# Expert second layer as one full 128-row matmul over a block-diagonal activation buffer that shares space with the stored tokens, with new expert order and scratch layout

A Trainium2 kernel in raw Bass for eight cores, reviewed for correctness before it was run.

## The reference

~~~python
import numpy as np
import jax
import jax.numpy as jnp
def _softmax(x, axis=-1):
    return jax.nn.softmax(x, axis=axis)
def _gelu(x):
    return jax.nn.gelu(x, approximate=True)
def _silu(x):
    return jax.nn.silu(x)
def _sigmoid(x):
    return jax.nn.sigmoid(x)
def _layernorm(x, axis=-1, eps=1e-5):
    m = jnp.mean(x, axis=axis, keepdims=True)
    v = jnp.var(x, axis=axis, keepdims=True)
    return (x - m) / jnp.sqrt(v + eps)
def _scatter_add(tgt, idx, src, axis=0):
    return tgt.at[idx].add(src)
def _segment_sum(src, seg, n):
    return jax.ops.segment_sum(src, seg, n)
kernel_name = 'mk_seq_postln_d1_jaxref_1024_3f1f4f'
def setup_inputs(seed: int = 0):
    np.random.seed(seed)
    _w = jnp.asarray
    def _L0_attn_setup():
        import jax, jax.numpy as jnp
        import numpy as np
        import math
        NUM_HEADS = 8
        EMB = 1024
        HEAD_DIM = 128
        B, T = (1, 4096)
        def sinusoidal_pe(T, d, dtype=jnp.float32):
            pos = jnp.arange(T, dtype=dtype)[:, None]
            inv_freq = jnp.exp(-math.log(10000.0) * jnp.arange(0, d, 2, dtype=dtype) / d)
            ang = pos * inv_freq[None, :]
            pe = jnp.zeros((T, d), dtype=dtype)
            pe = pe.at[:, 0::2].set(jnp.sin(ang))
            pe = pe.at[:, 1::2].set(jnp.cos(ang))
            return pe
        key = jax.random.key(seed)
        ks = jax.random.split(key, 6)
        s = lambda fan_in: 1.0 / math.sqrt(fan_in)
        x = jax.random.normal(ks[0], (B, T, EMB), dtype=jnp.float32)
        Wq = jax.random.normal(ks[1], (EMB, NUM_HEADS * HEAD_DIM), dtype=jnp.float32) * s(EMB)
        bq = jax.random.normal(ks[2], (NUM_HEADS * HEAD_DIM,), dtype=jnp.float32) * s(EMB)
        Wkv = jax.random.normal(ks[3], (EMB, 2 * HEAD_DIM), dtype=jnp.float32) * s(EMB)
        bkv = jax.random.normal(ks[4], (2 * HEAD_DIM,), dtype=jnp.float32) * s(EMB)
        Wo = jax.random.normal(ks[5], (NUM_HEADS * HEAD_DIM, EMB), dtype=jnp.float32) * s(NUM_HEADS * HEAD_DIM)
        return {'x': x, 'Wq': Wq, 'bq': bq, 'Wkv': Wkv, 'bkv': bkv, 'Wo': Wo}
    _L0_attn_in = _L0_attn_setup()
    def _L0_ffn_setup():
        import jax, jax.numpy as jnp
        import numpy as np
        DM, NEXPERTS, SETS, ESIZE = (1024, 32, 4, 32)
        B, S = (2, 8192)
        key = jax.random.key(seed)
        ks = jax.random.split(key, 7)
        sc = 0.02
        return {'x': jax.random.normal(ks[0], (B, S, DM), jnp.float32), 'Wc': jax.random.normal(ks[1], (DM, NEXPERTS, SETS), jnp.float32) * sc, 'bc': jax.random.normal(ks[2], (NEXPERTS, SETS), jnp.float32) * sc, 'W1': jax.random.normal(ks[3], (NEXPERTS, SETS, DM, ESIZE), jnp.float32) * sc, 'b1': jax.random.normal(ks[4], (NEXPERTS, SETS, ESIZE), jnp.float32) * sc, 'W2': jax.random.normal(ks[5], (NEXPERTS, SETS, DM, ESIZE), jnp.float32) * sc, 'b2': jax.random.normal(ks[6], (NEXPERTS, SETS, DM), jnp.float32) * sc}
    _L0_ffn_in = _L0_ffn_setup()
    _d = {
        "L0_attn_x": _L0_attn_in["x"],
        "L0_attn_Wq": _L0_attn_in["Wq"],
        "L0_attn_bq": _L0_attn_in["bq"],
        "L0_attn_Wkv": _L0_attn_in["Wkv"],
        "L0_attn_bkv": _L0_attn_in["bkv"],
        "L0_attn_Wo": _L0_attn_in["Wo"],
        "L0_ffn_Wc": _L0_ffn_in["Wc"],
        "L0_ffn_bc": _L0_ffn_in["bc"],
        "L0_ffn_W1": _L0_ffn_in["W1"],
        "L0_ffn_b1": _L0_ffn_in["b1"],
        "L0_ffn_W2": _L0_ffn_in["W2"],
        "L0_ffn_b2": _L0_ffn_in["b2"],
    }
    _x0 = _d["L0_attn_x"]
    _d["L0_attn_x"] = jax.random.normal(jax.random.fold_in(jax.random.key(seed), 1), (32, 2048, 1024), dtype=_x0.dtype)
    del _x0
    return _d
def reference(L0_attn_x, L0_attn_Wq, L0_attn_bq, L0_attn_Wkv, L0_attn_bkv, L0_attn_Wo, L0_ffn_Wc, L0_ffn_bc, L0_ffn_W1, L0_ffn_b1, L0_ffn_W2, L0_ffn_b2):
    def _L0_attn_ref(x, Wq, bq, Wkv, bkv, Wo):
        import jax, jax.numpy as jnp
        import numpy as np
        import math
        NUM_HEADS = 8
        EMB = 1024
        HEAD_DIM = 128
        B, T = (1, 4096)
        def sinusoidal_pe(T, d, dtype=jnp.float32):
            pos = jnp.arange(T, dtype=dtype)[:, None]
            inv_freq = jnp.exp(-math.log(10000.0) * jnp.arange(0, d, 2, dtype=dtype) / d)
            ang = pos * inv_freq[None, :]
            pe = jnp.zeros((T, d), dtype=dtype)
            pe = pe.at[:, 0::2].set(jnp.sin(ang))
            pe = pe.at[:, 1::2].set(jnp.cos(ang))
            return pe
        Bsz, Tlen, E = x.shape
        q = (x @ Wq + bq).reshape(Bsz, Tlen, NUM_HEADS, HEAD_DIM)
        kv = x @ Wkv + bkv
        k, v = (kv[..., :HEAD_DIM], kv[..., HEAD_DIM:])
        q = jnp.transpose(q, (0, 2, 1, 3))
        pe = sinusoidal_pe(Tlen, HEAD_DIM, x.dtype)
        q = q + pe[None, None, :, :]
        k = k + pe[None, :, :]
        scale = 1.0 / math.sqrt(HEAD_DIM)
        scores = jnp.einsum('bhqd,bkd->bhqk', q, k) * scale
        causal = jnp.tril(jnp.ones((Tlen, Tlen), dtype=bool))
        scores = jnp.where(causal[None, None, :, :], scores, jnp.finfo(scores.dtype).min)
        probs = jax.nn.softmax(scores, axis=-1)
        attn = jnp.einsum('bhqk,bkd->bhqd', probs, v)
        out = jnp.transpose(attn, (0, 2, 1, 3)).reshape(Bsz, Tlen, NUM_HEADS * HEAD_DIM)
        return out @ Wo
    def _L0_ffn_ref(x, Wc, bc, W1, b1, W2, b2):
        import jax, jax.numpy as jnp
        import numpy as np
        DM, NEXPERTS, SETS, ESIZE = (1024, 32, 4, 32)
        B, S = (2, 8192)
        b, s, d = x.shape
        g = Wc.shape[1]
        grouped = x.reshape(b, s // g, g, d)
        logits = jnp.einsum('bntd,des->bntes', grouped, Wc) + bc
        tie = jnp.linspace(0.0, 1e-06, g, dtype=x.dtype).reshape(-1, 1, 1)
        logits = logits + tie
        perm = (logits == jnp.max(logits, axis=-3, keepdims=True)).astype(x.dtype)
        permuted = jnp.einsum('bntd,bntes->bnesd', grouped, perm)
        inner = jax.nn.relu(jnp.einsum('bnesd,esdf->bnesf', permuted, W1) + b1)
        result_permuted = jnp.einsum('bnesf,esdf->bnesd', inner, W2) + b2
        result = jnp.einsum('bnesd,bntes->bntd', result_permuted, perm)
        return result.reshape(b, s, d)
    x = L0_attn_x
    x = _layernorm(x + _L0_attn_ref(x, L0_attn_Wq, L0_attn_bq, L0_attn_Wkv, L0_attn_bkv, L0_attn_Wo), axis=-1)
    x = _layernorm(x + _L0_ffn_ref(x, L0_ffn_Wc, L0_ffn_bc, L0_ffn_W1, L0_ffn_b1, L0_ffn_W2, L0_ffn_b2), axis=-1)
    return x
~~~

## The kernel before

This version passed the check below.

~~~python
import math
import numpy as np
import ml_dtypes
import concourse.bass as bass
import concourse.mybir as mybir
F32 = mybir.dt.float32
BF16 = mybir.dt.bfloat16
AF = mybir.ActivationFunctionType
ALU = mybir.AluOpType
AX = mybir.AxisListType
BF = ml_dtypes.bfloat16
KB = 1024
T, NSEQ, D, H, CH = 2048, 4, 1024, 8, 8
NT, NQB, NG = T // 128, T // 512, T // 32
NB = NSEQ * NQB
SCALE = 1.0 / math.sqrt(128.0)
CSHIFT = 12.0
EPS = 1e-5
ENGINES = ("sync", "gpsimd", "tensor", "vector", "scalar")
OWN = {"tensor": "sPE", "scalar": "sACT", "vector": "sDVE", "gpsimd": "sPOOL"}
class Prog:
    def __init__(self, nc):
        self.nc = nc
        self.streams = {e: [] for e in ENGINES}
        self.passed = {e: {} for e in ENGINES}
        self.count = {}
        self.sem = {}
        self.held = []
    def semaphore_of(self, name):
        if name not in self.sem:
            cm = self.nc.semaphore(name)
            self.sem[name] = cm.__enter__()
            self.held.append(cm)
            self.count[name] = 0
        return self.sem[name]
    def put(self, eng, build, after=(), sig=None, n=1):
        need = {}
        for tok in after:
            if tok is None:
                continue
            name, v = tok
            if v > self.passed[eng].get(name, 0):
                self.passed[eng][name] = v
                need.pop(name, None)
                need[name] = v
        tok = None
        if sig is not None:
            self.semaphore_of(sig)
            self.count[sig] += n
            tok = (sig, self.count[sig])
        self.streams[eng].append((build, list(need.items()), sig, n))
        return tok
    def pe(self, build, after=(), done=False):
        return self.put("tensor", build, after, "sPE" if done else None)
    def act(self, build, after=()):
        return self.put("scalar", build, after, "sACT")
    def dve(self, build, after=()):
        return self.put("vector", build, after, "sDVE")
    def pool(self, build, after=()):
        return self.put("gpsimd", build, after, "sPOOL")
    def dma(self, eng, out, in_, sig, after=()):
        return self.put(eng, lambda e: e.dma_start(out=out, in_=in_), after, sig, 16)
    def wait(self, eng, toks):
        self.put(eng, None, toks)
    def run(self, name, e):
        for build, need, sig, n in self.streams[name]:
            if build is None:
                for s, v in need:
                    e.wait_ge(self.sem[s], v)
                continue
            for s, v in need[:-1]:
                e.wait_ge(self.sem[s], v)
            i = build(e)
            if need:
                s, v = need[-1]
                i.wait_op(self.sem[s], v, "sem-ge")
            if sig is not None:
                i.then_inc(self.sem[sig], n)
def view(t, off, *dims):
    return bass.AP(t.tensor, t.offset + off, [[t.ap[0][0], 128]] + [list(d) for d in dims])
def build_nc():
    nc = bass.Bass("TRN2", target_bir_lowering=False)
    P = Prog(nc)
    def ext(name, shape, dt=F32):
        return nc.dram_tensor(name, shape, dt, kind="ExternalInput").ap()
    def internal(name, shape, dt):
        return nc.dram_tensor(name, shape, dt, kind="Internal").ap()
    dx = ext("x", [NSEQ, T, D])
    dxT = ext("xT", [NSEQ, D, T])
    dwq = ext("wq", [128, CH * 1024])
    dwkv = ext("wkv", [128, CH * 256])
    dwo = ext("wo", [128, CH * 1024])
    dwc = ext("wc", [128, CH * 128])
    dw1 = ext("w1", [8, 128, 4096])
    dw2 = ext("w2t", [16, 128, 2048])
    dbq = ext("bq", [128, CH])
    dbk = ext("bk", [128, 1])
    dbvb = ext("bvb", [128, 128])
    dbc = ext("bc", [128, 1])
    db1 = ext("b1", [128, 32])
    db2 = ext("b2", [128, 1024])
    dpe = ext("pe", [128, T])
    dtie = ext("tie", [128, 32])
    dident = ext("ident", [128, 128], BF16)
    dtri = ext("tri", [128, 128], BF16)
    dy = nc.dram_tensor("y", [NSEQ, T, D], F32, kind="ExternalOutput").ap()
    dx2 = internal("x2_scratch", [NSEQ, T, D], F32)
    drp = internal("rp_scratch", [128 * 64, D], BF16)
    cw1 = internal("cw1", [8, 128, 4096], BF16)
    cw2 = internal("cw2", [16, 128, 2048], BF16)
    o = [17 * KB]
    def at(name, shape, dtype, off):
        return nc.alloc_sbuf_tensor_at(name, shape, dtype, offset=off).ap()
    def take(n):
        r = o[0]
        o[0] = (o[0] + n + 31) & ~31
        return r
    def sb(name, cols, dtype):
        return at(name, [128, cols], dtype, take(cols * (4 if dtype == F32 else 2)))
    ident = sb("ident_s", 128, BF16)
    tri = sb("tri_s", 128, BF16)
    bq = sb("bq_s", CH, F32)
    bk = sb("bk_s", 1, F32)
    bvb = sb("bvb_s", 128, F32)
    bc = sb("bc_s", 1, F32)
    b1 = sb("b1_s", 32, F32)
    b2 = sb("b2_s", 1024, BF16)
    tie = sb("tie_s", 32, F32)
    mhalf = sb("mhalf", 1, F32)
    w_q = sb("w_q", CH * 1024, BF16)
    w_kv = sb("w_kv", CH * 256, BF16)
    w_o = sb("w_o", CH * 1024, BF16)
    w_c = sb("w_c", CH * 128, BF16)
    pe_s = sb("pe_s", 512, F32)
    xTb = sb("xTb", CH * 512, BF16)
    qT = [sb(f"qT{i}", 512, BF16) for i in range(10)]
    kT = [sb(f"kT{i}", 512, BF16) for i in range(5)]
    vS = [sb(f"vS{i}", 4 * 132, BF16) for i in range(5)]
    pr = [sb(f"pr{i}", 1024, BF16) for i in range(3)]
    pTn = [sb(f"pTn{i}", 512, BF16) for i in range(3)]
    atT = sb("atT", H * 512, BF16)
    xw = [sb(f"xw{i}", 1024, F32) for i in range(4)]
    x2T = [sb(f"x2T{i}", 512, BF16) for i in range(4)]
    lg = sb("lg", 512, F32)
    gm = sb("gm", 16, F32)
    rc = [sb(f"rc{i}", 2, F32) for i in range(2)]
    bst = [sb(f"bst{i}", 12, F32) for i in range(6)]
    bag = [sb(f"bag{i}", 2, F32) for i in range(6)]
    rsd = [sb(f"rsd{i}", 4, F32) for i in range(6)]
    x2b = sb("x2b", NT * 1024, BF16)
    pmT = [sb(f"pmT{i}", 512, BF16) for i in range(7)]
    pmt = sb("pmt", NT * 128, BF16)
    inr = sb("inr", 2048, BF16)
    U = take(48 * KB)
    assert o[0] <= 224 * KB - 256, o[0]
    rpn = [at(f"rpn{i}", [128, 4096], BF16, U + i * 8 * KB) for i in range(2)]
    w1s = [at(f"w1s{i}", [128, 4096], BF16, U + i * 8 * KB) for i in range(2)]
    rpe = [at(f"rpe{i}", [128, 4096], BF16, U + (2, 3, 0, 1)[i] * 8 * KB) for i in range(4)]
    gq = [at(f"gq{i}", [128, 8192], BF16, U + (1 + i) * 16 * KB) for i in range(2)]
    tmp = at("e1tmp", [128, 2048], F32, U + 16 * KB)
    w2s = [at(f"w2s{i}", [128, 2048], BF16, U + 32 * KB + i * 4 * KB) for i in range(2)]
    x2f = [at(f"x2f{i}", [128, 1024], F32, U + (40, 44, 32, 36)[i] * KB) for i in range(4)]
    S = [nc.alloc_psum_tensor(f"S{i}", [128, 1024], F32).ap() for i in range(2)]
    X = nc.alloc_psum_tensor("X", [128, 2048], F32).ap()
    PV = [X[:, 0:512], X[:, 512:1024]]
    MB = [X[:, 1024:1536], X[:, 1536:2048]]
    free = [None] * 8
    const_tok = {}
    def load(dst, src, key, eng="sync"):
        const_tok[key] = P.dma(eng, dst, src, "c_" + key)
    for dst, src, key in [(bq, dbq, "bq"), (bk, dbk, "bk"), (bvb, dbvb, "bvb"), (bc, dbc, "bc"), (b1, db1, "b1"),
                          (tie, dtie, "tie"), (ident, dident, "ident"), (tri, dtri, "tri")]:
        load(dst, src, key)
    P.pool(lambda e: e.memset(mhalf, -0.5))
    mhalf_tok = (OWN["gpsimd"], 1)
    ones_tok = None
    for i in range(5):
        ones_tok = P.dve(lambda e, i=i: e.memset(view(vS[i], 128, (132, 4)), 1.0))
    xT_tok, pe_tok, xw_tok = {}, {}, {}
    qkv_done = {}
    pe_free = {}
    def load_xT(n):
        s, qb = divmod(n, NQB)
        src = dxT[s].rearrange("(c p) t -> p c t", p=128)[:, :, qb * 512: qb * 512 + 512]
        xT_tok[n] = P.dma("gpsimd", xTb.rearrange("p (c t) -> p c t", c=CH), src, "d_xT", [qkv_done.get(n - 1)])
        pe_tok[n] = P.dma("sync", pe_s, dpe[:, qb * 512: qb * 512 + 512], "d_pe", [pe_free.get(n - 1)])
    load_xT(0)
    load(w_kv, dwkv, "wkv", "gpsimd")
    for i in range(4):
        load(view(w_q, i * 256, (1024, CH), (1, 256)),
             bass.AP(dwq.tensor, dwq.offset + i * 256, [[CH * 1024, 128], [1024, CH], [1, 256]]), f"wq{i}", "gpsimd")
    load(w_o, dwo, "wo", "gpsimd")
    load(w_c, dwc, "wc", "gpsimd")
    load(b2, db2, "b2", "gpsimd")
    cast1, cast2 = [None] * 8, [None] * 16
    def cast_piece(i, after):
        if i < 8:
            cast1[i] = P.dma("gpsimd", cw1[i], dw1[i], "d_cw1", [after])
        else:
            cast2[i - 8] = P.dma("gpsimd", cw2[i - 8], dw2[i - 8], "d_cw2", [after])
    ring = {"ids": [6, 7], "k": 0}
    def mbank():
        ids = ring["ids"]
        b = ids[ring["k"] % len(ids)]
        ring["k"] += 1
        ap = (S[b // 2][:, (b % 2) * 512: (b % 2) * 512 + 512] if b < 4 else X[:, (b - 4) * 512: (b - 4) * 512 + 512])
        return b, ap
    kv_tok = {}
    q_tok = {}
    qk_last = {}
    qk_over = set()
    def unit_q(n, h):
        b, ps = mbank()
        slot = qT[(8 * n + h) % 10]
        for c in range(CH):
            t = P.pe(lambda e, c=c: e.matmul(
                ps, w_q[:, c * 1024 + h * 128: c * 1024 + h * 128 + 128], xTb[:, c * 512: c * 512 + 512],
                start=(c == 0), stop=(c == CH - 1)),
                [xT_tok[n], const_tok[f"wq{h // 2}"], free[b]] if c == 0 else (), done=(c == CH - 1))
        before = divmod(8 * n + h - 10, 8)
        assert 8 * n + h < 10 or before in qk_over
        old = qk_last.get(before)
        free[b] = P.dve(lambda e: e.scalar_tensor_tensor(
            slot, ps, bq[:, h: h + 1], pe_s, ALU.add, ALU.add), [const_tok["bq"], pe_tok[n], old, t])
        q_tok[(n, h)] = free[b]
        qkv_done[n] = t
        pe_free[n] = free[b]
    def unit_k(n):
        b, ps = mbank()
        for c in range(CH):
            t = P.pe(lambda e, c=c: e.matmul(
                ps, w_kv[:, c * 256: c * 256 + 128], xTb[:, c * 512: c * 512 + 512],
                start=(c == 0), stop=(c == CH - 1)),
                [xT_tok[n], const_tok["wkv"], free[b]] if c == 0 else (), done=(c == CH - 1))
        free[b] = P.dve(lambda e: e.scalar_tensor_tensor(
            kT[n % 5], ps, bk, pe_s, ALU.add, ALU.add), [const_tok["bk"], pe_tok[n], t])
        kv_tok[n] = [free[b], None]
    def unit_v(n):
        b, ps = mbank()
        for t4 in range(4):
            for c in range(CH):
                t = P.pe(lambda e, c=c, t4=t4: e.matmul(
                    ps[:, t4 * 128: t4 * 128 + 128], xTb[:, c * 512 + t4 * 128: c * 512 + t4 * 128 + 128],
                    w_kv[:, c * 256 + 128: c * 256 + 256], start=(t4 == 0 and c == 0), stop=(c == CH - 1),
                    skip_group_check=True),
                    [xT_tok[n], const_tok["wkv"], free[b]] if t4 == 0 and c == 0 else (),
                    done=(t4 == 3 and c == CH - 1))
        free[b] = P.dve(lambda e: e.tensor_tensor(
            view(vS[n % 5], 0, (132, 4), (1, 128)), ps.rearrange("p (a b) -> p a b", a=4),
            view(bvb, 0, (0, 4), (1, 128)), ALU.add), [const_tok["bvb"], ones_tok, t])
        kv_tok[n][1] = free[b]
    pr_free = [None] * 3
    pv_tok = {"t": None}
    ptn_tok, ptn_free = {}, [None] * 3
    at_tok, at_free = {}, {}
    rc_free = [None, None]
    count = {"step": 0, "head": 0}
    def head_steps(qb):
        steps = [[(2 * p, 0, 0), (2 * p + 1, 0, 512)] for p in range(2 * qb)]
        k0 = 4 * qb
        steps.append([(k0, 0, 0), (k0 + 1, 128, 512)])
        steps.append([(k0 + 2, 256, 0), (k0 + 3, 384, 256)])
        return steps
    def emit_scores(n, h, tiles):
        s, qb = divmod(n, NQB)
        i = count["step"]
        count["step"] += 1
        sl, pl = i % 2, i % 3
        width = 0
        for kc, q0, col in tiles:
            slot = (4 * s + kc // 4) % 5
            w = 512 - q0
            width = max(width, col + w)
            bank = 2 * sl + col // 512
            t = P.pe(lambda e, kc=kc, q0=q0, col=col, w=w, slot=slot: e.matmul(
                S[sl][:, col: col + w], kT[slot][:, (kc % 4) * 128: (kc % 4) * 128 + 128],
                qT[(8 * n + h) % 10][:, q0: 512], start=True, stop=True, skip_group_check=True),
                [kv_tok[4 * s + kc // 4][0], q_tok[(n, h)], free[bank]], done=True)
        qk_last[(n, h)] = t
        if tiles[1][0] == 4 * qb + 3:
            qk_over.add((n, h))
        ex = P.act(lambda e: e.activation(
            out=pr[pl][:, 0: width], in_=S[sl][:, 0: width], func=AF.Exp, bias=-CSHIFT, scale=SCALE),
            [pr_free[pl], t])
        free[2 * sl] = ex
        free[2 * sl + 1] = ex
        ready = ex
        if tiles[0][0] >= 4 * qb:
            st = tiles[1][2]
            ready = P.dve(lambda e: e.tensor_tensor(
                view(pr[pl], 0, (st, 2), (1, 128)), view(pr[pl], 0, (st, 2), (1, 128)),
                view(tri, 0, (0, 2), (1, 128)), ALU.mult), [const_tok["tri"], ex])
        return (n, h, tiles, pl, ready)
    def emit_pv(job, first, last):
        n, h, tiles, pl, ready = job
        s = n // NQB
        for kc, q0, col in tiles:
            slot = (4 * s + kc // 4) % 5
            for sub in range(q0 // 128, 4):
                c0 = (sub % 2) * 132
                fin = last and kc == tiles[-1][0] and sub == 3
                end = (kc == tiles[-1][0] and sub == 3)
                t = P.pe(lambda e, kc=kc, q0=q0, col=col, sub=sub, c0=c0, slot=slot: e.matmul(
                    PV[sub // 2][:, c0: c0 + 129],
                    pr[pl][:, col + sub * 128 - q0: col + sub * 128 - q0 + 128],
                    vS[slot][:, (kc % 4) * 132: (kc % 4) * 132 + 129],
                    start=(first and kc == tiles[0][0] and sub % 2 == 0), stop=False, skip_group_check=True),
                    [kv_tok[4 * s + kc // 4][1], free[4 + sub // 2] if first else None, ready], done=end)
        pr_free[pl] = t
        pv_tok["t"] = t
        if last:
            emit_norm(n, h, t)
    def emit_norm(n, h, t):
        k = count["head"]
        count["head"] += 1
        slot = k % 3
        assert k < 3 or ptn_free[slot] is not None
        for hb in range(2):
            ra = P.dve(lambda e, hb=hb: e.reciprocal(rc[hb], view(PV[hb], 128, (132, 2))), [rc_free[hb], t])
            rc_free[hb] = P.dve(lambda e, hb=hb: e.tensor_tensor(
                view(pTn[slot], hb * 256, (128, 2), (1, 128)), view(PV[hb], 0, (132, 2), (1, 128)),
                view(rc[hb], 0, (1, 2), (0, 128)), ALU.mult), [ptn_free[slot], ra])
            free[4 + hb] = rc_free[hb]
        ptn_tok[(n, h)] = (slot, rc_free[1])
        ptn_free[slot] = None
        transposes.append((n, h, count["step"]))
    transposes = []
    def unit_t(n, h):
        slot, tok = ptn_tok[(n, h)]
        b, ps = mbank()
        pb = ps.bitcast(BF16)
        for sub in range(4):
            t = P.pe(lambda e, sub=sub: e.transpose(
                pb[:, sub * 128: sub * 128 + 128], pTn[slot][:, sub * 128: sub * 128 + 128], ident),
                [const_tok["ident"], free[b], tok], done=(sub == 3))
        ptn_free[slot] = t
        free[b] = P.dve(lambda e: e.tensor_copy(atT[:, h * 512: h * 512 + 512], pb[:, 0:512]), [at_free.get(n - 1), t])
        at_tok[(n, h)] = free[b]
    xw_free = [None] * 4
    spill_tok = {}
    x2b_tok = {}
    x2b_free = {}
    later = []
    soon = []
    def load_x(n, t4):
        s, qb = divmod(n, NQB)
        r0 = qb * 512 + t4 * 128
        xw_tok[(n, t4)] = P.dma("sync", xw[t4], dx[s, r0: r0 + 128, :], f"d_xw{t4}", [xw_free[t4]])
    def layer_norm(buf, stat, tok, half):
        t = P.dve(lambda e: e.bn_stats(bst[stat][:, half * 6: half * 6 + 6], buf[:, half * 512: half * 512 + 512]),
                  [tok] if half else [tok, stat_free[stat]])
        if half == 0:
            return t
        t = P.dve(lambda e: e.bn_aggr(bag[stat], bst[stat]), [t])
        t1 = P.pool(lambda e: e.tensor_scalar(
            rsd[stat][:, 0:1], bag[stat][:, 1:2], EPS, None, ALU.add), [t])
        t1 = P.pool(lambda e: e.tensor_tensor(
            rsd[stat][:, 1:2], rsd[stat][:, 0:1], mhalf, ALU.pow), [mhalf_tok, t1])
        t1 = P.pool(lambda e: e.tensor_tensor(
            rsd[stat][:, 2:3], bag[stat][:, 0:1], rsd[stat][:, 1:2], ALU.mult), [t1])
        t1 = P.pool(lambda e: e.tensor_scalar(
            rsd[stat][:, 3:4], rsd[stat][:, 2:3], -1.0, None, ALU.mult), [t1])
        return t1
    stat_free = [None] * 6
    def unit_wo(n, t4, half):
        s, qb = divmod(n, NQB)
        b, ps = mbank()
        for h in range(H):
            t = P.pe(lambda e, h=h: e.matmul(
                ps, atT[:, h * 512 + t4 * 128: h * 512 + t4 * 128 + 128],
                w_o[:, h * 1024 + half * 512: h * 1024 + half * 512 + 512], start=(h == 0), stop=(h == H - 1)),
                [const_tok["wo"], free[b], at_tok[(n, h)]] if h == 0 else [at_tok[(n, h)]], done=(h == H - 1))
        if t4 == 3 and half == 1:
            at_free[n] = t
        buf = xw[t4]
        free[b] = P.dve(lambda e: e.tensor_tensor(
            buf[:, half * 512: half * 512 + 512], buf[:, half * 512: half * 512 + 512], ps, ALU.add),
            [xw_tok[(n, t4)], t])
        t1 = layer_norm(buf, t4, free[b], half)
        if half == 0:
            return
        tt = qb * 4 + t4
        dst = x2b[:, tt * 1024: tt * 1024 + 1024]
        x2b_tok[(n, t4)] = P.pool(lambda e: e.tensor_scalar(
            dst, buf, rsd[t4][:, 1:2], rsd[t4][:, 3:4], ALU.mult, ALU.add), [x2b_free.get(s - 1), t1])
        t2 = P.pool(lambda e: e.tensor_scalar(
            buf, buf, rsd[t4][:, 1:2], rsd[t4][:, 3:4], ALU.mult, ALU.add), [x2b_tok[(n, t4)]])
        stat_free[t4] = t2
        spill_tok[(s, tt)] = P.dma("gpsimd", dx2[s, tt * 128: tt * 128 + 128, :], buf, f"d_sp{t4}", [t2])
        xw_free[t4] = spill_tok[(s, tt)]
        if n + 1 < NB:
            later.append((count["step"] + 8, lambda: load_x(n + 1, t4)))
    x2T_free = [None] * 4
    lg_free = {"t": None}
    pmT_tok, pmt_tok = {}, {}
    pmT_free = {}
    pmt_free = {}
    def gate_half(n, part):
        s, qb = divmod(n, NQB)
        copies = []
        def unit(ci):
            c = part * 4 + ci
            b, ps = mbank()
            pb = ps.bitcast(BF16)
            for t4 in range(4):
                tt = qb * 4 + t4
                t = P.pe(lambda e, t4=t4, tt=tt: e.transpose(
                    pb[:, t4 * 128: t4 * 128 + 128], x2b[:, tt * 1024 + c * 128: tt * 1024 + c * 128 + 128], ident),
                    [free[b], x2b_tok[(n, t4)]], done=(t4 == 3))
            free[b] = P.dve(lambda e: e.tensor_copy(x2T[ci], pb[:, 0:512]), [x2T_free[ci], t])
            copies.append(free[b])
        def logits():
            b, ps = mbank()
            for ci in range(4):
                c = part * 4 + ci
                t = P.pe(lambda e, c=c, ci=ci: e.matmul(
                    ps, w_c[:, c * 128: c * 128 + 128], x2T[ci], start=(ci == 0), stop=(ci == 3)),
                    [const_tok["wc"], free[b], copies[ci]] if ci == 0 else [copies[ci]], done=(ci == 3))
            for ci in range(4):
                x2T_free[ci] = t
            if part == 0:
                free[b] = P.dve(lambda e: e.tensor_tensor(
                    view(lg, 0, (32, 16), (1, 32)), view(ps, 0, (32, 16), (1, 32)),
                    view(tie, 0, (0, 16), (1, 32)), ALU.add), [const_tok["tie"], lg_free["t"], t])
                lg_free["t"] = free[b]
            else:
                free[b] = P.dve(lambda e: e.scalar_tensor_tensor(lg, ps, bc, lg, ALU.add, ALU.add),
                                [const_tok["bc"], lg_free["t"], t])
                t = P.dve(lambda e: e.tensor_reduce(gm, view(lg, 0, (32, 16), (1, 32)), AX.X, ALU.max), [free[b]])
                pmT_tok[n] = P.dve(lambda e: e.tensor_tensor(
                    view(pmT[n % 7], 0, (32, 16), (1, 32)), view(lg, 0, (32, 16), (1, 32)),
                    view(gm, 0, (1, 16), (0, 32)), ALU.is_equal), [pmT_free.get(n - 7), t])
                lg_free["t"] = pmT_tok[n]
        def perm():
            b, ps = mbank()
            pb = ps.bitcast(BF16)
            for t4 in range(4):
                t = P.pe(lambda e, t4=t4: e.transpose(
                    pb[:, t4 * 128: t4 * 128 + 128], pmT[n % 7][:, t4 * 128: t4 * 128 + 128], ident),
                    [free[b], pmT_tok[n]], done=(t4 == 3))
            free[b] = P.dve(lambda e: e.tensor_copy(
                pmt[:, qb * 512: qb * 512 + 512], pb[:, 0:512]), [pmt_free.get(s - 1), t])
            pmt_tok[n] = free[b]
        units = [lambda ci=ci: unit(ci) for ci in range(4)] + [logits]
        return units + ([perm] if part else [])
    def gate_units(n):
        return gate_half(n, 0) + gate_half(n, 1)
    w1_tok, w1_free = {}, [None, None]
    w2_tok, w2_free = {}, [None, None]
    rpn_free, rpe_free = [None, None], [None] * 4
    x2f_free = [None] * 4
    inr_tok, inr_free = {}, {}
    def load_w1(c):
        w1_tok[c] = P.dma("sync", w1s[c % 2], cw1[c], f"d_w1{c % 2}",
                          [cast1[7], rpe_free[2 + c % 2], w1_free[c % 2]])
    def e1_phase(s):
        ring_free = rpe_free + w2_free + x2f_free
        evac, e1_end = {}, {}
        def gather(c, k, pair):
            js = (2 * pair, 2 * pair + 1)
            done = {}
            for tl in range(4):
                tt = 4 * k + tl
                for j in js:
                    done[j] = P.pe(lambda e, j=j, tl=tl, tt=tt: e.matmul(
                        X[:, j * 512 + tl * 128: j * 512 + tl * 128 + 128],
                        x2b[j * 32: j * 32 + 32, tt * 1024 + c * 128: tt * 1024 + c * 128 + 128],
                        pmt[j * 32: j * 32 + 32, tt * 128: tt * 128 + 128],
                        start=(tl == 0), stop=True, tile_position=(32 * j, 0), skip_group_check=True),
                        [free[4 + j], pmt_tok[4 * s + k]], done=(tl == 3))
            if c == 7 and k == 3:
                x2b_free[s] = done[js[1]]
                pmt_free[s] = done[js[1]]
            return done
        def evacuate(c, k, done):
            for j, tok in done.items():
                def cast(e, j=j):
                    copy = e.copy if j % 2 == 0 else e.tensor_copy
                    return copy(view(gq[c % 2], j * 16 + 4 * k, (64, 128), (1, 4)),
                                view(X, j * 512, (1, 128), (128, 4)))
                before = ring_free if c < 2 else [e1_end[c - 2]]
                free[4 + j] = (P.act if j % 2 == 0 else P.dve)(cast, before + [tok])
                evac[(c, k, j)] = free[4 + j]
        def expert(c, r, part):
            for qq in range(4 * part, 4 * part + 4):
                for b in range(4):
                    q = r * 8 + qq
                    es = 8 * (q // 2) + 2 * b + q % 2
                    t = P.pe(lambda e, qq=qq, b=b, es=es: e.matmul(
                        S[r // 2][b * 32: b * 32 + 32, (r % 2) * 512 + qq * 64: (r % 2) * 512 + qq * 64 + 64],
                        w1s[c % 2][:, es * 32: es * 32 + 32], gq[c % 2][:, es * 64: es * 64 + 64],
                        start=(c == 0 and qq == 0), stop=(c == 7), tile_position=(0, 32 * b), skip_group_check=True),
                        [w1_tok[c], free[r] if c == 0 else None, evac[(c, 3, 2)], evac[(c, 3, 3)]],
                        done=(qq == 7 and b == 3))
            return t
        for i in range(64 + 9):
            if i < 64:
                c, k, part = i // 8, i % 8 // 2, i % 2
                got = gather(c, k, part)
            if i >= 9:
                c1, k1, part1 = (i - 9) // 8, (i - 9) % 8 // 2, (i - 9) % 2
                t = expert(c1, k1, part1)
                if k1 == 3 and part1 == 1:
                    e1_end[c1] = t
                    w1_free[c1 % 2] = t
                    if c1 + 2 < 8:
                        load_w1(c1 + 2)
                if c1 == 7 and part1 == 1:
                    v = P.dve(lambda e, k=k1: e.tensor_tensor(
                        view(tmp, k * 512, (64, 8), (1, 64)),
                        view(S[k // 2], (k % 2) * 512, (64, 8), (1, 64)),
                        view(b1, k * 8, (1, 8), (0, 64)), ALU.add),
                        [const_tok["b1"], e1_end[6], t])
                    free[k1] = v
                    inr_tok[(s, k1)] = P.act(lambda e, k=k1: e.activation(
                        out=inr[:, k * 512: k * 512 + 512], in_=tmp[:, k * 512: k * 512 + 512], func=AF.Relu),
                        [inr_free.get(s - 1), v])
            if i < 64:
                evacuate(c, k, got)
        done = inr_tok[(s, 3)]
        end = t
        w1_done[s] = end
        u_free[s] = [end, done]
        for i in range(2):
            load_w2(s, i)
    w1_done, u_free = {}, {}
    def load_w2(s, rr):
        w2_tok[(s, rr)] = P.dma("sync", w2s[rr % 2], cw2[rr], f"d_w2{rr % 2}",
                                [cast2[15], w2_free[rr % 2]] + u_free[s])
    rpn_evacs = {}
    rps_tok = {}
    rpe_tok, x2f_tok = {}, {}
    scat_done = {}
    def unit_e2(s, r, dh):
        b, ps = mbank()
        rr, rl, rt = r // 4, r % 4, r % 4
        for half in range(2):
            q = (r // 4) * 2 + half
            t = P.pe(lambda e, half=half, q=q: e.matmul(
                ps[half * 64: half * 64 + 64, :], inr[rt * 32: rt * 32 + 32, q * 64: q * 64 + 64],
                w2s[rr % 2][rt * 32: rt * 32 + 32, half * 1024 + dh * 512: half * 1024 + dh * 512 + 512],
                start=True, stop=True, tile_position=(32 * rt, 64 * half), skip_group_check=True),
                [w2_tok[(s, rr)], inr_tok[(s, q // 8)], free[b]], done=(half == 1))
        dst = rpn[rr % 2][:, rl * 1024 + dh * 512: rl * 1024 + dh * 512 + 512]
        wait = [w1_done[s], rpn_free[rr % 2], t]
        if dh == 0:
            free[b] = P.act(lambda e: e.copy(dst, ps), wait)
        else:
            free[b] = P.dve(lambda e: e.tensor_copy(dst, ps), wait)
        rpn_evacs[(rl, dh)] = free[b]
        if rl == 3 and dh == 1:
            w2_free[rr % 2] = t
            evs = [rpn_evacs[(a, hh)] for a in range(4) for hh in range(2)]
            if rr == 15:
                inr_free[s] = t
            def store():
                rps_tok[(s, rr)] = P.dma("scalar", bass.AP(drp.tensor, drp.offset + rr * 8 * 65536,
                                                         [[1024, 128], [131072, 4], [1, 1024]]),
                                         rpn[rr % 2].rearrange("p (a d) -> p a d", a=4), f"d_rps{rr % 2}",
                                         scat_done.get(s - 1, []) + evs)
                rpn_free[rr % 2] = rps_tok[(s, rr)]
                if rr == 15:
                    for tt in range(4):
                        load_rpe(s, tt)
                        load_x2f(s, tt)
            soon.append((count["step"] + 1, store))
            if rr + 2 < 16:
                load_w2(s, rr + 2)
    def load_rpe(s, tt):
        i = tt % 4
        rpe_tok[(s, tt)] = P.dma("sync", rpe[i].rearrange("p (j d) -> p j d", j=4),
                                 bass.AP(drp.tensor, drp.offset + tt * 1024, [[65536, 128], [16384, 4], [1, 1024]]),
                                 f"d_rpe{i}", [rps_tok[(s, 14)], rps_tok[(s, 15)], rpe_free[i]] + u_free[s])
    def load_x2f(s, tt):
        i = tt % 4
        x2f_tok[(s, tt)] = P.dma("sync", x2f[i], dx2[s, tt * 128: tt * 128 + 128, :], f"d_x2f{i}",
                                 [spill_tok[(s, tt)], x2f_free[i], w2_free[0], w2_free[1]] + u_free[s])
    y_tok = {}
    def unit_scatter(s, tt, dh):
        n = 4 * s + tt // 4
        pm = pmT[n % 7]
        c0 = (tt % 4) * 128
        b, ps = mbank()
        i = tt % 4
        P.pe(lambda e: e.matmul(ps, pm[:, c0: c0 + 128], b2[:, dh * 512: dh * 512 + 512], start=True, stop=False,
                                skip_group_check=True), [const_tok["b2"], pmT_tok[n], free[b]])
        for j in range(4):
            t = P.pe(lambda e, j=j: e.matmul(
                ps[j * 32: j * 32 + 32, :], pm[:, c0 + j * 32: c0 + j * 32 + 32],
                rpe[i][:, j * 1024 + dh * 512: j * 1024 + dh * 512 + 512], start=False, stop=True,
                tile_position=(0, 32 * j), skip_group_check=True), [rpe_tok[(s, tt)]], done=(j == 3))
        buf = x2f[i]
        free[b] = P.dve(lambda e: e.tensor_tensor(
            buf[:, dh * 512: dh * 512 + 512], buf[:, dh * 512: dh * 512 + 512], ps, ALU.add), [x2f_tok[(s, tt)], t])
        stat = 4 + tt % 2
        t1 = layer_norm(buf, stat, free[b], dh)
        if dh == 0:
            return
        if tt % 4 == 3:
            pmT_free[n] = t
        rpe_free[i] = t
        t2 = P.pool(lambda e: e.tensor_scalar(
            buf, buf, rsd[stat][:, 1:2], rsd[stat][:, 3:4], ALU.mult, ALU.add), [t1])
        stat_free[stat] = t2
        y_tok[(s, tt)] = P.dma("gpsimd", dy[s, tt * 128: tt * 128 + 128, :], buf, f"d_y{i}", [t2])
        x2f_free[i] = y_tok[(s, tt)]
        if tt + 4 < NT:
            load_rpe(s, tt + 4)
            later.append((count["step"] + 5, lambda: load_x2f(s, tt + 4)))
        else:
            scat_done[s] = [rpe_tok[(s, NT - 4 + a)] for a in range(4)]
    def spread(units, lo, hi):
        k = len(units)
        return [(lo + (hi - lo) * (i + 0.5) / k, u) for i, u in enumerate(units)]
    def flush(queue, step=None, keep=0):
        while len(queue) > keep and (step is None or queue[0][0] <= step):
            queue.pop(0)[1]()
    def attention(n):
        qb = n % NQB
        todo = []
        if n > 0:
            todo += spread([lambda t4=t4, hf=hf: unit_wo(n - 1, t4, hf) for t4 in range(4) for hf in range(2)],
                           0.02, 0.30 if qb == 0 else 0.14)
            todo += spread(gate_units(n - 1), 0.60 if qb == 0 else 0.45, 0.97 if qb == 0 else 0.75)
        if n + 1 < NB:
            todo += spread([lambda: unit_k(n + 1), lambda: unit_v(n + 1)]
                           + [lambda h=h: unit_q(n + 1, h) for h in range(8)], 0.2, 0.97)
        if n >= 5 and qb:
            s = n // NQB - 1
            second = [lambda r=r, dh=dh: unit_e2(s, r, dh) for r in range(64) for dh in range(2)]
            scatter = [lambda tt=tt, dh=dh: unit_scatter(s, tt, dh) for tt in range(NT) for dh in range(2)]
            if qb == 1:
                todo += spread(second[:80], 0.02, 0.97)
            elif qb == 2:
                todo += spread(second[80:], 0.02, 0.55) + spread(scatter[:6], 0.76, 0.97)
            else:
                todo += spread(scatter[6:], 0.02, 0.95)
        todo.sort(key=lambda a: a[0])
        per_head = head_steps(qb)
        steps = [(h, i) for h in range(H) for i in range(len(per_head))]
        wt = [0.55 if i == len(per_head) - 1 else 1.0 for h, i in steps]
        total = sum(wt)
        casts = [[], range(0, 8), range(8, 16), range(16, 24)][n] if n < 4 else []
        casts = [(len(steps) * (2 * i + 1) // 16, p) for i, p in enumerate(casts)]
        if n + 1 < NB:
            load_xT(n + 1)
        job = emit_scores(n, 0, per_head[0])
        run = 0.0
        for x, (h, i) in enumerate(steps):
            run += wt[x]
            nxt = None
            if x + 1 < len(steps):
                h2, i2 = steps[x + 1]
                nxt = emit_scores(n, h2, per_head[i2])
            frac = run / total if nxt else 2.0
            while x and transposes and transposes[0][0] < n:
                unit_t(*transposes.pop(0)[:2])
            while x and todo and todo[0][0] <= frac:
                todo.pop(0)[1]()
            if n == 0 or (n - 1) in at_free:
                while transposes and transposes[0][2] < count["step"] - 1:
                    unit_t(*transposes.pop(0)[:2])
            emit_pv(job, i == 0, i == len(per_head) - 1)
            job = nxt
            flush(soon, count["step"])
            flush(later, count["step"])
            if casts and casts[0][0] <= x:
                cast_piece(casts.pop(0)[1], pv_tok["t"])
    ring["ids"] = list(range(8))
    for t4 in range(4):
        load_x(0, t4)
    unit_k(0)
    unit_v(0)
    for h in range(8):
        unit_q(0, h)
    ring["ids"] = [6, 7]
    for n in range(NB):
        attention(n)
        if n >= 4 and n % NQB == 0:
            e1_phase(n // NQB - 1)
        if n >= 3 and n % NQB == 3:
            flush(soon)
            flush(later)
            load_w1(0)
            load_w1(1)
    s = NSEQ - 1
    ring["ids"] = list(range(8))
    while transposes:
        unit_t(*transposes.pop(0)[:2])
    for t4 in range(4):
        for hf in range(2):
            unit_wo(NB - 1, t4, hf)
    for u in gate_units(NB - 1):
        u()
    e1_phase(s)
    for r in range(64):
        for dh in range(2):
            unit_e2(s, r, dh)
        flush(soon)
    for tt in range(NT):
        for dh in range(2):
            unit_scatter(s, tt, dh)
        flush(later, keep=2 if tt + 4 < NT else 0)
    P.wait("sync", [(k, v) for k, v in P.count.items() if k.startswith("d_")])
    with nc.Block() as block:
        @block.sync
        def _(e):
            P.run("sync", e)
        @block.gpsimd
        def _(e):
            P.run("gpsimd", e)
        @block.tensor
        def _(e):
            P.run("tensor", e)
        @block.vector
        def _(e):
            P.run("vector", e)
        @block.scalar
        def _(e):
            P.run("scalar", e)
    for cm in P.held:
        cm.__exit__(None, None, None)
    return nc
def host_constants():
    pos = np.arange(T, dtype=np.float64)[:, None]
    inv_freq = np.exp(-math.log(10000.0) * np.arange(0, 128, 2, dtype=np.float64) / 128)
    ang = pos * inv_freq[None, :]
    pe = np.zeros((T, 128), dtype=np.float64)
    pe[:, 0::2] = np.sin(ang)
    pe[:, 1::2] = np.cos(ang)
    tie = np.broadcast_to(np.linspace(0.0, 1e-6, 32, dtype=np.float32), (128, 32)).copy()
    ident = np.eye(128, dtype=BF)
    tri = np.triu(np.ones((128, 128), dtype=np.float32)).astype(BF)
    return dict(pe=np.ascontiguousarray(pe.T).astype(np.float32), tie=tie, ident=ident, tri=tri)
def expert_of(q, b):
    return 8 * (q // 2) + 2 * b + q % 2
def host_weights(W):
    def chunks(w, cols):
        return np.ascontiguousarray(w.reshape(8, 128, cols).transpose(1, 0, 2)).reshape(128, 8 * cols).astype(np.float32)
    W1 = W["W1"].reshape(128, 8, 128, 32)
    w1 = np.ascontiguousarray(W1.transpose(1, 2, 0, 3)).reshape(8, 128, 4096).astype(np.float32)
    W2 = W["W2"].reshape(128, 1024, 32)
    w2 = np.zeros((16, 128, 2048), dtype=np.float32)
    b1f = W["b1"].reshape(128, 32)
    b1 = np.zeros((128, 32), dtype=np.float32)
    for q in range(32):
        for b in range(4):
            e = expert_of(q, b)
            w2[q // 2, b * 32:(b + 1) * 32, (q % 2) * 1024:(q % 2) * 1024 + 1024] = W2[e].T
            b1[b * 32:(b + 1) * 32, q] = b1f[e]
    return dict(wq=chunks(W["Wq"], 1024), wkv=chunks(W["Wkv"], 256), wo=chunks(W["Wo"], 1024),
                wc=chunks(W["Wc"].reshape(1024, 128), 128), w1=w1, w2t=w2,
                bq=np.ascontiguousarray(W["bq"].reshape(8, 128).T).astype(np.float32),
                bk=W["bkv"][:128].reshape(128, 1).astype(np.float32),
                bvb=np.broadcast_to(W["bkv"][128:], (128, 128)).copy().astype(np.float32),
                bc=W["bc"].reshape(128, 1).astype(np.float32), b1=b1,
                b2=W["b2"].reshape(128, 1024).astype(np.float32))
from concourse.bass_utils import run_bass_kernel_spmd
_NC_CACHE = [None]
def kernel(L0_attn_x, L0_attn_Wq, L0_attn_bq, L0_attn_Wkv, L0_attn_bkv, L0_attn_Wo,
           L0_ffn_Wc, L0_ffn_bc, L0_ffn_W1, L0_ffn_b1, L0_ffn_W2, L0_ffn_b2):
    x = np.ascontiguousarray(np.asarray(L0_attn_x, dtype=np.float32))
    n_cores = 8
    per = x.shape[0] // n_cores
    W = dict(Wq=np.asarray(L0_attn_Wq), bq=np.asarray(L0_attn_bq),
             Wkv=np.asarray(L0_attn_Wkv), bkv=np.asarray(L0_attn_bkv),
             Wo=np.asarray(L0_attn_Wo), Wc=np.asarray(L0_ffn_Wc),
             bc=np.asarray(L0_ffn_bc), W1=np.asarray(L0_ffn_W1),
             b1=np.asarray(L0_ffn_b1), W2=np.asarray(L0_ffn_W2),
             b2=np.asarray(L0_ffn_b2))
    shared = dict(host_weights(W), **host_constants())
    if _NC_CACHE[0] is None:
        _NC_CACHE[0] = build_nc()
    nc = _NC_CACHE[0]
    in_maps = []
    for c in range(n_cores):
        xs = x[c * per:(c + 1) * per]
        in_maps.append(dict(x=xs, xT=np.ascontiguousarray(xs.transpose(0, 2, 1)), **shared))
    res = run_bass_kernel_spmd(nc, in_maps, core_ids=list(range(n_cores)))
    return np.concatenate([np.asarray(r["y"]) for r in res.results], axis=0)
~~~

## The change

The second expert matmul used only 32 of the 128 contraction rows, with two tiled matmuls per output bank. The change lays the ReLU output of four experts out as a block-diagonal 128x128 operand, so one full-array matmul handles four experts and 32 groups. The 16 KB buffer is placed in the upper half of `x2b`, which is dead after the gather; it is zeroed on GpSimd and its diagonal blocks are filled by ScalarE and GpSimd. Experts are renumbered to `4 * q + b`, and the DRAM scratch is reordered so that its rows move in 4 KB runs.

~~~diff
--- before.py
+++ after.py
@@ -146,12 +146,13 @@
     rc = [sb(f"rc{i}", 2, F32) for i in range(2)]
     bst = [sb(f"bst{i}", 12, F32) for i in range(6)]
     bag = [sb(f"bag{i}", 2, F32) for i in range(6)]
     rsd = [sb(f"rsd{i}", 4, F32) for i in range(6)]
-    x2b = sb("x2b", NT * 1024, BF16)
+    XB = take(NT * 1024 * 2)
+    x2b = at("x2b", [128, NT * 1024], BF16, XB)
+    inr = at("inr", [128, 64 * 128], BF16, XB + 16 * KB)
     pmT = [sb(f"pmT{i}", 512, BF16) for i in range(7)]
     pmt = sb("pmt", NT * 128, BF16)
-    inr = sb("inr", 2048, BF16)
     U = take(48 * KB)
     assert o[0] <= 224 * KB - 256, o[0]
     rpn = [at(f"rpn{i}", [128, 4096], BF16, U + i * 8 * KB) for i in range(2)]
     w1s = [at(f"w1s{i}", [128, 4096], BF16, U + i * 8 * KB) for i in range(2)]
@@ -381,9 +382,9 @@
             return
         tt = qb * 4 + t4
         dst = x2b[:, tt * 1024: tt * 1024 + 1024]
         x2b_tok[(n, t4)] = P.pool(lambda e: e.tensor_scalar(
-            dst, buf, rsd[t4][:, 1:2], rsd[t4][:, 3:4], ALU.mult, ALU.add), [x2b_free.get(s - 1), t1])
+            dst, buf, rsd[t4][:, 1:2], rsd[t4][:, 3:4], ALU.mult, ALU.add), [x2b_free.get(s - 1), inr_free.get(s - 1) if qb > 1 else None, t1])
         t2 = P.pool(lambda e: e.tensor_scalar(
             buf, buf, rsd[t4][:, 1:2], rsd[t4][:, 3:4], ALU.mult, ALU.add), [x2b_tok[(n, t4)]])
         stat_free[t4] = t2
         spill_tok[(s, tt)] = P.dma("gpsimd", dx2[s, tt * 128: tt * 128 + 128, :], buf, f"d_sp{t4}", [t2])
@@ -454,9 +455,9 @@
         w1_tok[c] = P.dma("sync", w1s[c % 2], cw1[c], f"d_w1{c % 2}",
                           [cast1[7], rpe_free[2 + c % 2], w1_free[c % 2]])
     def e1_phase(s):
         ring_free = rpe_free + w2_free + x2f_free
-        evac, e1_end = {}, {}
+        evac, e1_end, zero = {}, {}, {}
         def gather(c, k, pair):
             js = (2 * pair, 2 * pair + 1)
             done = {}
             for tl in range(4):
@@ -467,11 +468,13 @@
                         x2b[j * 32: j * 32 + 32, tt * 1024 + c * 128: tt * 1024 + c * 128 + 128],
                         pmt[j * 32: j * 32 + 32, tt * 128: tt * 128 + 128],
                         start=(tl == 0), stop=True, tile_position=(32 * j, 0), skip_group_check=True),
                         [free[4 + j], pmt_tok[4 * s + k]], done=(tl == 3))
-            if c == 7 and k == 3:
+            if c == 7 and k == 3 and pair == 1:
                 x2b_free[s] = done[js[1]]
                 pmt_free[s] = done[js[1]]
+                for r in range(4):
+                    zero[r] = P.pool(lambda e, r=r: e.memset(inr[:, r * 2048: r * 2048 + 2048].bitcast(F32), 0.0), [x2b_free[s]])
             return done
         def evacuate(c, k, done):
             for j, tok in done.items():
                 def cast(e, j=j):
@@ -483,10 +486,9 @@
                 evac[(c, k, j)] = free[4 + j]
         def expert(c, r, part):
             for qq in range(4 * part, 4 * part + 4):
                 for b in range(4):
-                    q = r * 8 + qq
-                    es = 8 * (q // 2) + 2 * b + q % 2
+                    es = 4 * (r * 8 + qq) + b
                     t = P.pe(lambda e, qq=qq, b=b, es=es: e.matmul(
                         S[r // 2][b * 32: b * 32 + 32, (r % 2) * 512 + qq * 64: (r % 2) * 512 + qq * 64 + 64],
                         w1s[c % 2][:, es * 32: es * 32 + 32], gq[c % 2][:, es * 64: es * 64 + 64],
                         start=(c == 0 and qq == 0), stop=(c == 7), tile_position=(0, 32 * b), skip_group_check=True),
@@ -511,17 +513,25 @@
                         view(S[k // 2], (k % 2) * 512, (64, 8), (1, 64)),
                         view(b1, k * 8, (1, 8), (0, 64)), ALU.add),
                         [const_tok["b1"], e1_end[6], t])
                     free[k1] = v
-                    inr_tok[(s, k1)] = P.act(lambda e, k=k1: e.activation(
-                        out=inr[:, k * 512: k * 512 + 512], in_=tmp[:, k * 512: k * 512 + 512], func=AF.Relu),
-                        [inr_free.get(s - 1), v])
+                    relus = []
+                    for b in range(4):
+                        dst = bass.AP(inr.tensor, inr.offset + 32 * b * inr.ap[0][0] + k1 * 2048 + b * 32,
+                                      [[inr.ap[0][0], 32], [128, 16], [1, 32]])
+                        src = tmp[b * 32: b * 32 + 32, k1 * 512: k1 * 512 + 512].rearrange("p (a g) -> p a g", g=32)
+                        if b < 2:
+                            relus.append(P.act(lambda e, dst=dst, src=src: e.activation(
+                                out=dst, in_=src, func=AF.Relu), [zero[k1], v]))
+                        else:
+                            relus.append(P.pool(lambda e, dst=dst, src=src: e.tensor_scalar(
+                                dst, src, 0.0, None, ALU.max), [zero[3], relus[2] if b == 3 else None, v]))
+                    inr_tok[(s, k1)] = [relus[1], relus[3]]
             if i < 64:
                 evacuate(c, k, got)
-        done = inr_tok[(s, 3)]
         end = t
         w1_done[s] = end
-        u_free[s] = [end, done]
+        u_free[s] = [end] + inr_tok[(s, 3)]
         for i in range(2):
             load_w2(s, i)
     w1_done, u_free = {}, {}
     def load_w2(s, rr):
@@ -530,35 +540,35 @@
     rpn_evacs = {}
     rps_tok = {}
     rpe_tok, x2f_tok = {}, {}
     scat_done = {}
-    def unit_e2(s, r, dh):
+    def unit_e2(s, q, hf, dh):
         b, ps = mbank()
-        rr, rl, rt = r // 4, r % 4, r % 4
-        for half in range(2):
-            q = (r // 4) * 2 + half
-            t = P.pe(lambda e, half=half, q=q: e.matmul(
-                ps[half * 64: half * 64 + 64, :], inr[rt * 32: rt * 32 + 32, q * 64: q * 64 + 64],
-                w2s[rr % 2][rt * 32: rt * 32 + 32, half * 1024 + dh * 512: half * 1024 + dh * 512 + 512],
-                start=True, stop=True, tile_position=(32 * rt, 64 * half), skip_group_check=True),
-                [w2_tok[(s, rr)], inr_tok[(s, q // 8)], free[b]], done=(half == 1))
-        dst = rpn[rr % 2][:, rl * 1024 + dh * 512: rl * 1024 + dh * 512 + 512]
+        rr, ql = q // 2, q % 2
+        t = P.pe(lambda e: e.matmul(
+            ps, inr[:, (q * 2 + hf) * 128: (q * 2 + hf) * 128 + 128],
+            w2s[rr % 2][:, ql * 1024 + dh * 512: ql * 1024 + dh * 512 + 512], start=True, stop=True),
+            inr_tok[(s, q // 8)] + [free[b], w2_tok[(s, rr)]], done=True)
+        at0 = (ql * 2 + hf) * 1024 + dh * 512
+        dst = rpn[rr % 2][:, at0: at0 + 512]
         wait = [w1_done[s], rpn_free[rr % 2], t]
         if dh == 0:
             free[b] = P.act(lambda e: e.copy(dst, ps), wait)
         else:
             free[b] = P.dve(lambda e: e.tensor_copy(dst, ps), wait)
-        rpn_evacs[(rl, dh)] = free[b]
-        if rl == 3 and dh == 1:
+        rpn_evacs[dh] = free[b]
+        if ql == 1 and hf == 1 and dh == 1:
             w2_free[rr % 2] = t
-            evs = [rpn_evacs[(a, hh)] for a in range(4) for hh in range(2)]
+            evs = [rpn_evacs[0], rpn_evacs[1]]
             if rr == 15:
                 inr_free[s] = t
             def store():
-                rps_tok[(s, rr)] = P.dma("scalar", bass.AP(drp.tensor, drp.offset + rr * 8 * 65536,
-                                                         [[1024, 128], [131072, 4], [1, 1024]]),
-                                         rpn[rr % 2].rearrange("p (a d) -> p a d", a=4), f"d_rps{rr % 2}",
-                                         scat_done.get(s - 1, []) + evs)
+                for b in range(4):
+                    rps_tok[(s, rr)] = P.dma(
+                        "scalar", bass.AP(drp.tensor, drp.offset + (8 * rr + b) * 65536,
+                                          [[2048, 32], [4 * 65536, 2], [1, 2048]]),
+                        rpn[rr % 2][b * 32: b * 32 + 32, :].rearrange("p (a d) -> p a d", a=2),
+                        f"d_rps{rr % 2}", scat_done.get(s - 1, []) + evs)
                 rpn_free[rr % 2] = rps_tok[(s, rr)]
                 if rr == 15:
                     for tt in range(4):
                         load_rpe(s, tt)
@@ -567,10 +577,10 @@
             if rr + 2 < 16:
                 load_w2(s, rr + 2)
     def load_rpe(s, tt):
         i = tt % 4
-        rpe_tok[(s, tt)] = P.dma("sync", rpe[i].rearrange("p (j d) -> p j d", j=4),
-                                 bass.AP(drp.tensor, drp.offset + tt * 1024, [[65536, 128], [16384, 4], [1, 1024]]),
+        rpe_tok[(s, tt)] = P.dma("sync", rpe[i].rearrange("p (j d) -> p j d", j=2),
+                                 bass.AP(drp.tensor, drp.offset + tt * 2048, [[65536, 128], [32768, 2], [1, 2048]]),
                                  f"d_rpe{i}", [rps_tok[(s, 14)], rps_tok[(s, 15)], rpe_free[i]] + u_free[s])
     def load_x2f(s, tt):
         i = tt % 4
         x2f_tok[(s, tt)] = P.dma("sync", x2f[i], dx2[s, tt * 128: tt * 128 + 128, :], f"d_x2f{i}",
@@ -586,9 +596,9 @@
                                 skip_group_check=True), [const_tok["b2"], pmT_tok[n], free[b]])
         for j in range(4):
             t = P.pe(lambda e, j=j: e.matmul(
                 ps[j * 32: j * 32 + 32, :], pm[:, c0 + j * 32: c0 + j * 32 + 32],
-                rpe[i][:, j * 1024 + dh * 512: j * 1024 + dh * 512 + 512], start=False, stop=True,
+                rpe[i][:, (j % 2 * 2 + j // 2) * 1024 + dh * 512: (j % 2 * 2 + j // 2) * 1024 + dh * 512 + 512], start=False, stop=True,
                 tile_position=(0, 32 * j), skip_group_check=True), [rpe_tok[(s, tt)]], done=(j == 3))
         buf = x2f[i]
         free[b] = P.dve(lambda e: e.tensor_tensor(
             buf[:, dh * 512: dh * 512 + 512], buf[:, dh * 512: dh * 512 + 512], ps, ALU.add), [x2f_tok[(s, tt)], t])
@@ -626,9 +636,10 @@
             todo += spread([lambda: unit_k(n + 1), lambda: unit_v(n + 1)]
                            + [lambda h=h: unit_q(n + 1, h) for h in range(8)], 0.2, 0.97)
         if n >= 5 and qb:
             s = n // NQB - 1
-            second = [lambda r=r, dh=dh: unit_e2(s, r, dh) for r in range(64) for dh in range(2)]
+            second = [lambda q=q, hf=hf, dh=dh: unit_e2(s, q, hf, dh)
+                      for q in range(32) for hf in range(2) for dh in range(2)]
             scatter = [lambda tt=tt, dh=dh: unit_scatter(s, tt, dh) for tt in range(NT) for dh in range(2)]
             if qb == 1:
                 todo += spread(second[:80], 0.02, 0.97)
             elif qb == 2:
@@ -692,12 +703,13 @@
             unit_wo(NB - 1, t4, hf)
     for u in gate_units(NB - 1):
         u()
     e1_phase(s)
-    for r in range(64):
-        for dh in range(2):
-            unit_e2(s, r, dh)
-        flush(soon)
+    for q in range(32):
+        for hf in range(2):
+            for dh in range(2):
+                unit_e2(s, q, hf, dh)
+            flush(soon)
     for tt in range(NT):
         for dh in range(2):
             unit_scatter(s, tt, dh)
         flush(later, keep=2 if tt + 4 < NT else 0)
@@ -731,10 +743,8 @@
     tie = np.broadcast_to(np.linspace(0.0, 1e-6, 32, dtype=np.float32), (128, 32)).copy()
     ident = np.eye(128, dtype=BF)
     tri = np.triu(np.ones((128, 128), dtype=np.float32)).astype(BF)
     return dict(pe=np.ascontiguousarray(pe.T).astype(np.float32), tie=tie, ident=ident, tri=tri)
-def expert_of(q, b):
-    return 8 * (q // 2) + 2 * b + q % 2
 def host_weights(W):
     def chunks(w, cols):
         return np.ascontiguousarray(w.reshape(8, 128, cols).transpose(1, 0, 2)).reshape(128, 8 * cols).astype(np.float32)
     W1 = W["W1"].reshape(128, 8, 128, 32)
@@ -744,9 +754,9 @@
     b1f = W["b1"].reshape(128, 32)
     b1 = np.zeros((128, 32), dtype=np.float32)
     for q in range(32):
         for b in range(4):
-            e = expert_of(q, b)
+            e = 4 * q + b
             w2[q // 2, b * 32:(b + 1) * 32, (q % 2) * 1024:(q % 2) * 1024 + 1024] = W2[e].T
             b1[b * 32:(b + 1) * 32, q] = b1f[e]
     return dict(wq=chunks(W["Wq"], 1024), wkv=chunks(W["Wkv"], 256), wo=chunks(W["Wo"], 1024),
                 wc=chunks(W["Wc"].reshape(1024, 128), 128), w1=w1, w2t=w2,
~~~

## The check

The check is the build for the chip, then a run in the instruction-level simulator with its race detector on. The run must end, and the outputs must be finite and agree with the reference within bounds. The ways it can end:

A. it passes
B. a data race: two accesses to the same memory (SBUF, PSUM or DRAM) that nothing orders, a PSUM bank conflict among them
C. a semaphore race: a wait that different increments can meet, or an increment or clear that is not ordered with a wait and can change what the wait sees
D. deadlock or hang: instructions wait on each other for ever, whether the build finds the cycle, the simulator stops, or the run times out
E. NaN or inf turns up in an output or on the way
F. wrong values: finite, but they differ from the reference by more than the check allows
G. a read of memory that was never written or still holds another tile's data, or an access out of bounds
H. the build refuses the kernel: no space, an operand or instruction that the hardware rules do not allow, or a check of the builder such as low-precision accumulation
I. the chip stops the program with an error

## The review, before the run

**Overlay of `inr` on `x2b` (highest risk).** `inr` sits at `XB + 16 * KB` and is 64*128*2 = 16 KB. It therefore covers `x2b` columns 8192..16383, which are tiles 8..15 (`qb` 2 and 3).
- Last readers of the tokens are the gather matmuls. The memsets wait on `x2b_free[s]`, which is `done[3]` of `c == 7, k == 3, pair == 1`, the last gather matmul in PE order. The added `pair == 1` makes the memsets appear once.
- In the other direction, the next sequence's `qb` 2 and 3 writes add `inr_free.get(s - 1) if qb > 1`. That token is set in `unit_e2` at `rr == 15`, emitted during attention `qb == 2`. The first such write (`unit_wo` for `qb` 2) is emitted during attention `qb == 3`, so the key exists by then.
- Writes for `qb` 0 and 1 land in the lower half while the second layer still reads `inr`; the two are disjoint.

**Zero, then fill.** Four memsets cover 2048 bf16 columns each, as 1024 fp32 words, so every byte of `inr` is written.
- ScalarE blocks wait on `zero[k1]`. GpSimd blocks wait on `zero[3]`, and b=3 also waits on `relus[2]`.
- PE waits on both tokens of `inr_tok`, and `sPOOL` at `relus[3]` lies above every memset.
- The four memsets are not chained to one another, nor is b=3 of one `k1` to b=2 of the next. The counts rely on GpSimd instructions completing in issue order. No two of these unchained instructions touch the same bytes.

**Indices.**
- `tmp` column is qq*64 + p, with p = j*16 + tt. Splitting by 32 gives a = 2*qq + p//32, so the destination is k1*2048 + a*128 + b*32 + g. This equals `(q * 2 + hf) * 128` plus 32b + g.
- The output row is 32b + g and the expert is 4q + b. `es`, `w2`, and `b1` all use that order.
- The store address is (8rr + b + 4ql)*65536 + g*2048 + hf*1024 + d, and 8rr + 4ql + b = 4q + b. The maximum inside an expert is 31*2048 + 1024 + 1023 = 65535, so it is in bounds.
- The load reads tt*2048 + j2*32768, since 16*2048 = 32768. The tile then holds j2*2048 + hf*1024 with j = 2*hf + j2, which is the `(j % 2 * 2 + j // 2) * 1024` in `unit_scatter`.

**`d_rps` semaphores.** Four stores of 16 share one semaphore, so each `rr` adds 64. Only the last token is ever waited on, and that total needs all four. The next group on that semaphore starts only after both evacuating engines have waited on `rpn_free`. `evs` shrinks to two tokens, but `put` already reduced the old eight to the highest count per engine.

**Queue order.** There are still eight units per `rr`, so `second[:80]` cuts at `rr` = 10 as before. The store runs one step later, before `rr + 2` starts. The final loop flushes after every two units, as before.

**`tmp` and the shared region.** GpSimd now reads `tmp` too. `u_free` carries `end` and both ReLU tokens, so `load_w2`, `load_rpe`, and `load_x2f` stay ordered.

**PSUM.** The new matmul has `start=True, stop=True` over 128x512, waits on `free[b]`, and drops `skip_group_check`. At the end it uses banks that held expert groups, all written with `skip_group_check=True`. `unit_wo` already follows never-stopped PV groups without the flag.

**Build rules.** The blocks start at partitions 0, 32, 64, and 96 with 32 rows. The fp32 view is 4-byte aligned. GpSimd touches only SBUF. Total space falls by 4 KB.

**Deadlock.** Every token names an instruction emitted earlier, so no cycle is possible.

**Numerics.** Off-diagonal terms are exact zeros times finite weights. `max(x, 0)` rounded to bf16 matches the ReLU.

**Least trusted place.** The unchained GpSimd memsets, with ScalarE waiting on an intermediate count (`zero[k1]`). The widening `bitcast(F32)` comes second.

A 83%, B 5%, C 4%, D 1%, E 1%, F 2%, G 1%, H 3%, I 0%.

Forecast: A

## The result

The version passed the check. It also gave the right result on a Trainium2 chip.

## Why

The version passed. No run with a part left out is shown, so what follows rests on the code and on that one result. Each broken variant named here was not run.

**Place of the overlay.** `inr` starts at `XB + 16 * KB` and is 16 KB long, so it covers `x2b` tiles 8 to 15, which belong to `qb` 2 and 3. The second layer of sequence s - 1 is emitted during the next sequence's attention at `qb` 1 and 2. During attention at `qb` 1, `unit_wo` writes `x2b` tiles 0 to 3 of the new sequence, and at `qb` 2 it writes tiles 4 to 7. These lie in the lower half. Tiles 8 to 11 are written only in attention at `qb` 3, after the last `unit_e2`. Had `inr` been placed at `XB`, new tokens would have landed on activations still to be read, and `inr_free.get(s - 1)` would not yet have held a token to wait on.

**Tokens before zeros.** The memsets wait on `x2b_free[s]`. Under `if c == 7 and k == 3 and pair == 1:` that is the last gather matmul, with `j` 3 and `tl` 3. With the old condition, the branch would also have run for pair 0. A first set of memsets would then have waited only on `done[1]`, while pair 1 still had to read tiles 12 to 15 on partitions 64 to 127: an unordered write against a read.

**Activations before new tokens.** The line with `inr_free.get(s - 1) if qb > 1 else None` states this order. It also follows from a longer path. The GpSimd write waits on `t1`, which follows a VectorE add that waits on the `unit_wo` matmul. That matmul stands behind every `unit_e2` matmul of the older sequence in the in-order PE queue. Leaving out the token would therefore probably not have broken this schedule.

**Zeros before diagonal blocks.** ScalarE waits on `zero[k1]`, the memset of just the 2048 columns it fills. GpSimd waits on `zero[3]`. PE waits on `inr_tok[(s, k1)] = [relus[1], relus[3]]`. `relus[1]` covers both ScalarE blocks, given that ScalarE finishes its instructions in issue order. `relus[3]` waits on `relus[2]`, so it covers both GpSimd blocks. Without the memset, the off-diagonal blocks would hold old tokens, and on a chip the full 128-row contraction would add those tokens times other experts' weights to each result.

**Layouts.** Group p = j*16 + tt splits into hf = p // 32 and g = p % 32. The output row is 32b + g, the expert is 4q + b, and `es`, `w2` and `b1` agree on it. The store puts expert 4q + b at g*2048 + hf*1024. The load takes tt*2048 + j2*32768, with g = tt + 16*j2. The SBUF block is thus j2*2 + hf, which is `(j % 2 * 2 + j // 2)` in `unit_scatter`. Keeping the old `j * 1024` would have exchanged j 1 and j 2: finite but wrong values.

**Four stores on one semaphore.** Each `rr` adds 64 to `d_rps0` or `d_rps1`, and only the fourth store's total is waited on. The next group on that semaphore needs evacuations that waited on `rpn_free`. A wait on an earlier store's count could have been met by a mixture of increments from several stores.

**Not settled.** The four memsets are not chained to one another. That `zero[k1]` names one particular memset rests on GpSimd instructions finishing in issue order. The pass agrees with this but does not isolate it.

## On a chip

The Trainium skill, "DMA: Bandwidth & Descriptors", says that intermediate counts can be met before an earlier DMA has fully landed. By the code, only the full total of the four stores is awaited, and the chip run gave the right result. No run shown isolates the order in which the unchained memsets finish on the chip.

## The review in hindsight

The forecast of A was right. Two steps decided it. One placed the writers of the overlay in time: "Writes for `qb` 0 and 1 land in the lower half while the second layer still reads `inr`; the two are disjoint." The other carried a group index through ReLU block, output row, store, load and scatter with numbers, ending at `(j % 2 * 2 + j // 2) * 1024`.

The account of `pair == 1` is thinner than the code allows. The review says that it "makes the memsets appear once". The stronger reason is that nothing would have ordered the memsets of pair 0 against the gathers of pair 1. The review also treats the `inr_free` token as what orders activations before new tokens. The chain through the PE queue, the VectorE add and `t1` gives the same order. Neither point changes the forecast.

The place named as least trusted, the unchained memsets, rests on an assumption about issue order that the code alone does not close, and it was rightly marked so.

## What to carry to other kernels

When a buffer is laid over part of another, list which tiles of the host buffer are written while the guest is still live, and check that the wait token already exists when the waiting instruction is emitted. When a block that ran harmlessly several times gains a side effect, such as a memset, check the condition on every trip on which it fires. When several DMAs share a semaphore, wait only on the total, and start the next group only after that. When a scratch layout changes, carry one index through every view, from writer to last reader.
